# A change to a kernel

A Trainium2 kernel in raw Bass. Each change is traced through the code before it is run; then its result is given, and at the end why.

## The inputs

The reference program's inputs, by name, type and shape:

~~~text
L0_attn_x: float32 [2, 2048, 256]
L0_attn_cos: float32 [512, 128]
L0_attn_sin: float32 [512, 128]
L0_attn_Wq: float32 [256, 1024]
L0_attn_Wk: float32 [256, 3072]
L0_attn_Wv: float32 [256, 3072]
L0_attn_Wb: float32 [256, 24]
L0_attn_Wa: float32 [256, 8]
L0_attn_A_log: float32 [8]
L0_attn_dt_bias: float32 [8]
L0_attn_conv_q: float32 [1024, 4]
L0_attn_conv_k: float32 [3072, 4]
L0_attn_conv_v: float32 [3072, 4]
L0_attn_Wg: float32 [256, 1024]
L0_attn_rms_weight: float32 [128]
L0_attn_Wo: float32 [1024, 256]
L0_ffn_gate_w: float32 [8, 256]
L0_ffn_gate_b: float32 [8]
L0_ffn_up_w: float32 [8, 816, 256]
L0_ffn_up_b: float32 [8, 816]
L0_ffn_gp_w: float32 [8, 816, 256]
L0_ffn_gp_b: float32 [8, 816]
L0_ffn_down_w: float32 [8, 256, 816]
L0_ffn_down_b: float32 [8, 256]
~~~

## The kernel

This version passes the check below. Parts that the changes do not touch are left out, as marked.

~~~python
from contextlib import ExitStack
import numpy as np
import concourse.bass as bass
from concourse import mybir
F32 = mybir.dt.float32
F16 = mybir.dt.float16
BF16 = mybir.dt.bfloat16
U16 = mybir.dt.uint16
U32 = mybir.dt.uint32
I32 = mybir.dt.int32
ALU = mybir.AluOpType
ACT = mybir.ActivationFunctionType
AX = mybir.AxisListType
P = 128
B, T, D = 2, 2048, 256
KT = D // P
H, NH, DH = 8, 3, 128
TAPS = 4
CH = 32
UN = 8
TB = CH * UN
NTB = T // TB
NIT = B * H * NTB
XW = T + TAPS
PW = TB + TAPS - 1
NTILE = 2 * NH + 2
NCONV = NTILE - 1
HC = NTILE * DH
LEVELS = 7
E, F = 8, 816
FT = -(-F // P)
FP = FT * P
NTT = B * T // P
NB = B * T // 512
QUARTER = KT * FP // 4
NPIECE = 12 * E
# ... lines 37 to 42 stand in the diff
R_KQ = 4
R_V = 2
R_ROWS = 4
R_INV = 4
R_GATE = 4
R_SQ = 1
R_LEV = 1
R_W = 3
R_RAW = 2
R_PACC = 2
R_O = 2
STAGES = 8
WR = 3
MASKED = -30000.0
EPS_K, EPS_RMS, EPS_LN = 1e-6, 1e-5, 1e-5
def constants():
    p = np.arange(P)
    j, t = p // CH, p % CH
    o = 4 * t + j
    before = (o[:, None] < o[None, :]) & (j[:, None] < NH)
# ... lines 63 to 67 left out
        later, earlier = o[:, None], o[None, :]
# ... lines 69 to 76 left out
    c = np.concatenate([ident, neg, later_t, upto_t, ones, same, (p[:, None] < p[None, :]).astype(np.float32),
                        np.broadcast_to(row.astype(np.float32), (P, row.size))], 1)
# ... lines 79 to 81 left out
def half(t, l, later):
# ... lines 83 to 91 left out
def at_least(eng, sem, value):
    if isinstance(value, int) and value <= 0:
        return
    eng.wait_ge(sem, value)
def build(nc, x_t, x_rows, w_all, w_z, conv_w, a_log, dt_bias, rms_w, w_o, consts, masks,
          gate_w, gate_b, up_w, up_b, gp_w, gp_b, down_w, down_b, out):
    x_slots = nc.dram_tensor("x_slots", (E * B * T, D), F32).ap()
    y_slots = nc.dram_tensor("y_slots", (NSLOT * TS, D), F32).ap()
# ... lines 100 to 102 left out
    w_dram = nc.dram_tensor("w_parts_scratch", (H, P, 2 * KT * HC), U16).ap()
    ctx = ExitStack()
    with ctx:
        def sem(name):
            return ctx.enter_context(nc.semaphore(name))
        attention_scope = ExitStack()
        scope = attention_scope
        def sb(name, shape, dt):
            return scope.enter_context(nc.sbuf_tensor(name, shape, dt))
        bank = [ctx.enter_context(nc.psum_tensor(f"bank{i}", [P, 512], F32)) for i in range(8)]
# ... lines 113 to 115 left out
        conv_sb = sb("conv_sb", [P, H, NCONV, TAPS], F32)
# ... lines 117 to 125 left out
        no_rows = sb("no_rows", [P, 2 * D], F32)
        with ExitStack() as setup_scope:
# ... lines 128 to 136 left out
            beta = sb("beta", [P, B * H, T // CH], F32)
            g_full = sb("g_full", [P, B * H, T // CH], F32)
            work_a = sb("work_a", [P, B * H, T // CH], F32)
            work_b = sb("work_b", [P, B * H, T // CH], F32)
            g_hi = sb("g_hi", [P, B * H, T // CH], BF16)
            alog_sb = sb("alog_sb", [96, H], F32)
            dt_sb = sb("dt_sb", [96, H], F32)
            consts_in, x_in, z_in, small_in, x_split_a, x_split_b = map(
                sem, ("consts_in", "x_in", "z_in", "small_in", "x_highs", "x_lows"))
# ... lines 146 to 152 left out
            with nc.Block() as block:
                @block.sync
                def _(sp):
                    sp.dma_start(x_stage[:].rearrange("p a b c -> p (a b c)"), x_t).then_inc(x_in, 16)
# ... lines 157 to 169 left out
                    for h in range(H):
                        sp.wait_ge(w_low, h + 1)
                        sp.dma_start(w_dram[h], w_pair[h % WR][:].rearrange("p a b c -> p (a b c)")).then_inc(w_stored[h % WR], 16)
                        if h + WR < H:
                            load_head(h + WR)
                    for i in range(WR):
                        sp.wait_ge(w_stored[i], 16 * len(range(i, H, WR)))
                    sp.wait_ge(x_stored, 16)
                @block.gpsimd
                def _(pool):
                    for h in range(H):
                        pool.wait_ge(w_high, h + 1)
                        nc.gpsimd.tensor_tensor(w_pair[h % WR][:, 1].bitcast(BF16), w_stage[:, h % WR],
                                                w_pair[h % WR][:, 0].bitcast(F16), ALU.subtract).then_inc(w_low, 1)
                @block.scalar
                def _(act):
                    def weight_high(h):
# ... lines 187 to 189 left out
                        nc.scalar.activation(w_pair[h % WR][:, 0].bitcast(F16), w_stage[:, h % WR], ACT.Copy).then_inc(w_high, 1)
                    act.wait_ge(z_in, 16)
                    nc.scalar.activation(wz_parts[:, 0].bitcast(F16), wz_stage[:], ACT.Copy).then_inc(wz_high, 1)
                    act.wait_ge(x_in, 16)
                    for k in range(KT):
                        nc.scalar.activation(x_parts[:, 0, k].bitcast(F16), x_stage[:, k], ACT.Copy).then_inc(x_split_a, 1)
                    act.wait_ge(small_in, 64)
                    nc.scalar.activation(alog_sb[:], alog_sb[:], ACT.Exp).then_inc(ac, 1)
                    nc.scalar.activation(neg_rms[:], rms_raw[:], ACT.Copy, scale=-1.0)
# ... lines 199 to 201 left out
                    nc.scalar.activation(beta[0:96], work_a[0:96], ACT.Exp).then_inc(ac, 1)
# ... lines 203 to 206 left out
                    nc.scalar.activation(work_a[0:96], work_a[0:96], ACT.Exp, scale=-1.0).then_inc(ac, 1)
# ... lines 208 to 210 left out
                    for i in range(6):
                        act.wait_ge(cum_done, i + 1)
                        kind, half = i // 2, i % 2
# ... lines 214 to 219 left out
                def _(pe):
                    pe.wait_ge(x_split_b, KT)
                    pe.wait_ge(wz_low, 1)
                    for i in range(NB):
                        b, c0 = i // (NB // B), TAPS - 1 + (i % (NB // B)) * 512
                        first = True
                        for k in range(KT):
                            for wp, xp in ((0, 0), (0, 1), (1, 0)):
# ... lines 228 to 231 left out
                                first = False
# ... lines 233 to 235 left out
                    for i in range(6):
                        kind, half = i // 2, i % 2
                        w = (laterb, uptob, onesb)[kind]
                        rhs = g_parts[0:96, half * (NIT // 2):(half + 1) * (NIT // 2), :].rearrange("p a b -> p (a b)")
                        nc.tensor.matmul(bank[i][:], w[0:96, :], rhs, start=True, stop=True).then_inc(cum_done, 1)
                @block.vector
                def _(dve):
                    v = nc.vector
                    dve.wait_ge(wz_high, 1)
                    v.tensor_tensor(wz_parts[:, 1].bitcast(BF16), wz_stage[:], wz_parts[:, 0].bitcast(F16),
                                    ALU.subtract).then_inc(wz_low, 1)
                    for k in range(KT):
                        dve.wait_ge(x_split_a, k + 1)
                        v.tensor_tensor(x_parts[:, 1, k].bitcast(BF16), x_stage[:, k], x_parts[:, 0, k].bitcast(F16),
                                        ALU.subtract).then_inc(x_split_b, 1)
# ... lines 251 to 260 left out
                    for i in range(NB):
                        dve.wait_ge(zp_done, i + 1)
                        v.tensor_copy(z_t[:, i * 512:(i + 1) * 512], bank[i][0:32, :]).then_inc(zt_done, 1)
# ... lines 264 to 274 left out
                    v.tensor_scalar(beta[0:96], beta[0:96], 1.0, None, ALU.add).then_inc(dv, 1)
# ... lines 276 to 288 left out
                    v.tensor_tensor(work_a[0:96], work_a[0:96], work_b[0:96], ALU.add).then_inc(dv, 1)
# ... lines 290 to 296 left out
                    v.tensor_scalar(g_full[0:96], g_full[0:96], -1.0, None, ALU.mult).then_inc(dv, 1)
# ... lines 298 to 304 left out
                    v.tensor_tensor(gf[0:96], gf[0:96], gh[0:96], ALU.subtract).then_inc(dv, 1)
# ... lines 306 to 309 left out
                    v.tensor_tensor(gp[64:96], gf[64:96], gh[64:96], ALU.subtract).then_inc(dv, 1)
# ... lines 311 to 314 left out
                    v.tensor_scalar(tables[:, :, 2, :], tables[:, :, 2, :], -1.0, None, ALU.mult).then_inc(dv, 1)
                    dve.wait_ge(dv, 13)
                    v.memset(tables[:, ::NTB, 2:4, 0:1], 0.0)
        with ExitStack() as loop_scope:
# ... lines 319 to 343 left out
            first = [sb(f"first{g}", [P, 4, P], F16) for g in range(2)]
# ... lines 345 to 376 left out
            class Count:
                def __init__(self, name, order):
                    self.sem, self.order, self.places = sem(name), order, [key for key, _ in order]
                def upto(self, key, n):
                    place = self.places.index(key)
                    slot = n + self.order[place][1]
                    return 1 + sum(min(max(slot - s + (i < place), 0), NIT) for i, (_, s) in enumerate(self.order))
            def done(eng, count, key, n, *more):
                if n >= 0:
                    eng.wait_ge(count.sem, count.upto(max((key,) + more, key=lambda k: count.upto(k, NIT // 2)), n))
# ... lines 387 to 487 left out
            with nc.Block() as block:
# ... lines 489 to 545 left out
                def _(pe):
                    mm = nc.tensor.matmul
                    @at_stage
                    def project(c, k):
# ... lines 550 to 557 left out
                        first = True
                        for kt in range(KT):
                            for wp, xp in ((0, 0), (0, 1), (1, 0)):
# ... lines 561 to 564 left out
                                first = False
# ... lines 566 to 783 left out
                def _(act):
# ... lines 785 to 855 left out
                    def keep_w(c, k):
                        done(act, sol_made, c, k.n)
                        a(w_sol[k.i % R_W][:, c], chain(k), ACT.Copy).then_inc(sol_kept.sem, 1)
# ... lines 859 to 870 left out
                    def var_root(k):
                        act.wait_ge(var_ln_made, k.n + 1)
                        at_least(act, scaled, k.n)
                        a(rstd[:], ln_v[:], ACT.Exp, scale=-0.5).then_inc(rstd_made, 1)
# ... lines 875 to 938 left out
                def _(dve):
# ... lines 940 to 953 left out
                    def tap(c, i, k):
                        at = CHANNELS.index(c)
# ... lines 956 to 960 left out
                        v.scalar_tensor_tensor(acc, bank[at % 2][:, i:i + TB], conv_sb[:, k.h, c, i:i + 1], acc, ALU.mult,
                                               ALU.add).then_inc(tap_step.sem if i < TAPS - 1 else tapped.sem, 1)
                    @at_stage
                    def small_sq(k):
                        done(dve, rows_made, "norms", k.n)
                        v.tensor_scalar(k_sq[k.i % 2][0:96], ROWS[0:96, 0:UN], EPS_K, None, ALU.add).then_inc(rows_kept.sem, 1)
                    @at_stage
                    def small_r(k):
                        done(dve, rows_kept, "norms", k.n)
                        v.reciprocal(r2[k.i % 2][:], k_sq[k.i % 2][:]).then_inc(small_step.sem, 1)
                    @at_stage
                    def small_c(k):
                        done(dve, small_step, "reciprocal", k.n)
                        v.tensor_tensor(c_n[k.i % 2][:], r2[k.i % 2][:], tables[:, k.place, 0, :], ALU.mult)
                        v.tensor_tensor(c_k[k.i % 2][:], r2[k.i % 2][:], tables[:, k.place, 1, :], ALU.mult).then_inc(small_step.sem, 1)
# ... lines 976 to 988 left out
                    def first_level(g, k):
                        done(dve, high_made, g, k.n)
                        v.tensor_tensor(half(first[g][:], 0, 1), half(n_high[k.i % 2][g][:], 0, 1),
                                        half(mask4(0), 0, 1), ALU.mult).then_inc(first_made.sem, 1)
# ... lines 993 to 1013 left out
                    def keep_fix(g, k):
                        done(dve, x_made, ("fix", g), k.n)
                        v.scalar_tensor_tensor(inv_t[k.i % R_INV][:, 4 * g:4 * g + 4].rearrange("p a b -> p (a b)"),
                                               invt[k.i % R_LEV][g][:].rearrange("p a b -> p (a b)"), 2.0, LEVX[:],
                                               ALU.mult, ALU.add).then_inc(x_kept.sem, 1)
                    @at_stage
                    def right_side(c, k):
# ... lines 1021 to 1023 left out
                        v.scalar_tensor_tensor(rhs[k.i % 2][:], chain(k), tables[:, k.place, 2, c:c + 1],
                                               v_rows[k.i % R_ROWS][:, c], ALU.mult, ALU.add).then_inc(rhs_made.sem, 1)
# ... lines 1026 to 1032 left out
                    def sum_squares(k):
# ... lines 1034 to 1036 left out
                        v.scalar_tensor_tensor(v_sum[:], o_sum[:], 1.0 / (EPS_RMS * DH * DH), ROWS[:, 0:2], ALU.mult, ALU.add)\
                            .then_inc(rows_kept.sem, 1)
                    @at_stage
                    def gated_outputs(k):
# ... lines 1041 to 1043 left out
                        v.scalar_tensor_tensor(y_buf[k.i % 2][:], ROWS[:, 0:TB], neg_rms[:, 0:1], gate[k.i % R_GATE][:],
                                               ALU.mult, ALU.mult).then_inc(rows_kept.sem, 1)
# ... lines 1046 to 1109 left out
                def _(pool):
                    tt = nc.gpsimd.tensor_tensor
                    @at_stage
                    def g_rows(k):
                        done(pool, tt_made, "decays", k.n - 1)
                        tt(g_upto[:], g_parts[0:96, k.place, :, None].broadcast_to([96, UN, CH]),
                           uptob[0:96, None, 0:CH].broadcast_to([96, UN, CH]), ALU.mult).then_inc(g_made, 1)
                    @at_stage
                    def spread_decay(g, k):
                        done(pool, tt_kept, "decays", k.n)
                        done(pool, rows_kept, ("gram", g), k.n - 1)
                        tt(decay[:, 4 * g:4 * g + 4], decay_tok[:, 4 * g:4 * g + 4, None, :].broadcast_to([P, 4, 4, CH]),
                           cst[:, C_SAME].rearrange("p (o a b) -> p o a b", o=1, a=4).broadcast_to([P, 4, 4, CH]), ALU.add)\
                            .then_inc(spread.sem, 1)
                    @at_stage
                    def square(k):
# ... lines 1126 to 1128 left out
                        tt(squares[k.i % R_SQ][:], keys, keys, ALU.mult).then_inc(squared, 1)
                    @at_stage
                    def square_q(k):
# ... lines 1132 to 1134 left out
                        tt(q_sq[k.i % R_GATE][:], queries, queries, ALU.mult).then_inc(q_squared, 1)
                    @at_stage
                    def tap(c, i, k):
                        acc, src = pool_acc[turn_of(c, k, ON_POOL, R_PACC)][:], raw_in[turn_of(c, k, ON_POOL, R_RAW)][:, i:i + TB]
                        if i == 0:
                            done(pool, silu_done, *before(c, k, ON_POOL, R_PACC))
                            done(pool, raw_kept, c, k.n)
                            nc.gpsimd.tensor_scalar(acc, src, conv_sb[:, k.h, c, 0:1], None, ALU.mult).then_inc(pool_step.sem, 1)
                            return
                        at = TAPS * len(ON_POOL) * k.n + TAPS * ON_POOL.index(c) + i
                        done(pool, pool_step, (c, i - 1), k.n)
                        nc.gpsimd.tensor_scalar(tap_now[:], src, conv_sb[:, k.h, c, i:i + 1], None, ALU.mult).then_inc(scaled_tap, 1)
                        pool.wait_ge(scaled_tap, at - at // TAPS)
                        tt(acc, tap_now[:], acc, ALU.add).then_inc(pool_step.sem if i < TAPS - 1 else pool_tapped.sem, 1)
                    @at_stage
                    def minus_one(g, k):
                        done(pool, rows_kept, ("gram", g), k.n)
                        tt(n_t[g][:], n_t[g][:], cst[:, C_ID, None, :].broadcast_to([P, 4, P]), ALU.subtract)\
                            .then_inc(minus_made.sem, 1)
                    @at_stage
                    def low(g, k):
                        done(pool, high_made, g, k.n)
                        done(pool, tt_made, ("residual", g), k.n - 1)
                        tt(n_low[g][:], n_t[g][:], n_high[k.i % 2][g][:], ALU.subtract).then_inc(low_made.sem, 1)
                    @at_stage
                    def scale_outputs(k):
                        pool.wait_ge(rstd_made, k.n + 1)
                        done(pool, rows_made, "outputs", k.n - 1)
                        tt(o_norm[:], o_rows[k.i % R_O][:], rstd[:, :, None].broadcast_to([P, 2, P]), ALU.mult).then_inc(scaled, 1)
                    @at_stage
                    def piece(k):
                        e, c = k.tb, k.i % (B * H) - 1
# ... lines 1167 to 1175 left out
                        tt(e_pair[i][:, 1].bitcast(BF16), e_raw[i][:], e_pair[i][:, 0].bitcast(F16), ALU.subtract).then_inc(e_low, 1)
# ... lines 1177 to 1182 left out
                        square(k[0])
                        g_rows(k[0])
                        spread_decay(0, k[0])
                        spread_decay(1, k[0])
                        minus_one(0, k[0])
                        minus_one(1, k[0])
                        tap(6, 0, k[0])
                        tap(6, 1, k[0])
                        low(0, k[0])
                        square_q(k[1])
                    run_bodies(body)
        attention_scope.close()
        experts(nc, ctx, bank, y_dram, e_dram, x_slots, y_slots, x_rows, w_o, consts, gate_w, gate_b, up_w, up_b, gp_w, gp_b,
                down_w, down_b, out)
def experts(nc, ctx, bank, y_dram, e_dram, x_slots, y_slots, x_rows, w_o, consts, gate_w, gate_b, up_w, up_b, gp_w, gp_b,
            down_w, down_b, out):
    def sem(name):
# ... lines 1200 to 1210 stand in the diff
    mv = sb("mv", [P, NTT, 2], F32)
    sd = sb("sd", [P, NTT], F32)
    rs = sb("rs", [P, NTT], F32)
    eps_ln = sb("eps_ln", [P, 1], F32)
    idf = sb("idf", [P, P], F32)
    gw = sb("gw", [P, KT, E], F32)
    gb = sb("gb", [P, E], F32)
    rank = sb("rank", [P, R_END], F32)
    beforeb = sb("beforeb", [P, P], BF16)
    onesb2 = sb("onesb2", [P, P], BF16)
    logits = sb("logits", [P, NTT, E], F32)
    prob = sb("prob", [P, GRP, E], F32)
    tmp = sb("tmp", [P, GRP, E], F32)
    zmax = sb("zmax", [P, GRP], F32)
    zsum = sb("zsum", [P, GRP], F32)
    top = sb("top", [P, GRP, 8], F32)
    topi = sb("topi", [P, GRP, 8], U32)
    topf = sb("topf", [P, GRP, 8], F32)
    idx = sb("idx", [P, E], F32)
    sel = sb("sel", [P, 2, GRP, E], F32)
    either = sb("either", [P, GRP, E], BF16)
    ranks = sb("ranks", [P, GRP, E], F32)
    slot_f = sb("slot_f", [P, 2, NTT], F32)
    slot = sb("slot", [P, 2, NTT], U32)
    share = sb("share", [P, 2, NTT], F32)
    base = [sb(f"base{i}", [P, E], F32) for i in range(2)]
    counts = sb("counts", [P, E], F32)
    over = sb("over", [P, E, 16], F32)
    tiles = sb("tiles", [P, E], F32)
    upto_e = sb("upto_e", [P, E, E], F32)
    ends = sb("ends", [P, E], F32)
    passed = sb("passed", [P, NSLOT, E], F32)
    skipped = sb("skipped", [P, NSLOT, E], F32)
    tile_e = sb("tile_e", [P, NSLOT], F32)
    tile_s = sb("tile_s", [P, NSLOT], F32)
    tile_r = sb("tile_r", [P, NSLOT], F32)
    plan = sb("plan", [1, 2, NSLOT], I32)
    starts = sb("starts", [P, E], F32)
    shift = sb("shift", [P, E], F32)
    jump = sb("jump", [P, E], F32)
    jumps = sb("jumps", [P, 2 * NTT, E - 1], F32)
# ... lines 1252 to 1258 stand in the diff
    sd_made = sem("sd_made")
    consts_b = sem("consts_b")
    rt, exped, r_top, ranked, slotted, scattered, based, planned = map(sem, (
        "route_step", "route_exp", "route_top", "ranked", "slotted", "scattered", "based", "planned"))
    RSTEPS = 17
    with nc.Block() as block:
        @block.sync
        def _(sp):
            for dst, src in ((wo[:].rearrange("p a b -> p (a b)"), w_o), (idf[:], consts[:, 0:P]),
                             (gw[:].rearrange("p a b -> p (a b)"), gate_w), (gb[:], gate_b),
                             (rank[:], consts[:, 6 * P:6 * P + R_END])):
# ... lines 1270 to 1281 stand in the diff
            nc.gpsimd.iota(topi[:, 0, :], pattern=[[1, E]], base=0, channel_multiplier=0).then_inc(idx_set, 1)
            pool.wait_ge(idx_set, 2)
# ... lines 1284 to 1290 stand in the diff
                            in_=x2[:, i], in_offset=None).then_inc(scattered, 16)
            pool.wait_ge(scattered, 16 * 2 * NTT)
        @block.scalar
        def _(act):
            act.wait_ge(idx_set, 2)
# ... lines 1296 to 1364 stand in the diff
            v = nc.vector
            def scale_rows(i):
                dve.wait_ge(sd_made, i + 1)
                v.reciprocal(rs[:, i:i + 1], sd[:, i:i + 1]).then_inc(rs_made, 1)
# ... lines 1369 to 1419 stand in the diff
            dve.wait_ge(idx_set, 3)
# ... lines 1421 to 1439 stand in the diff
            v.tensor_tensor(counts[:], base[NG % 2][:], rank[:, R_BASE:R_BASE + E], ALU.subtract).then_inc(planned, 1)
            dve.wait_ge(planned, 1)
            v.tensor_tensor(over[:], counts[:, :, None].broadcast_to([P, E, 16]),
                            rank[:, None, R_STEP:R_STEP + 16].broadcast_to([P, E, 16]), ALU.is_gt).then_inc(planned, 1)
            dve.wait_ge(planned, 2)
            v.tensor_reduce(tiles[:], over[:], AX.X, ALU.add).then_inc(planned, 1)
            dve.wait_ge(planned, 3)
            v.tensor_tensor(upto_e[:], rank[:, R_TRI:R_TRI + E * E].rearrange("p (a b) -> p a b", a=E),
                            tiles[:, None, :].broadcast_to([P, E, E]), ALU.mult).then_inc(planned, 1)
            dve.wait_ge(planned, 4)
            v.tensor_reduce(ends[:], upto_e[:], AX.X, ALU.add).then_inc(planned, 1)
            dve.wait_ge(planned, 5)
            v.tensor_tensor(passed[:], rank[:, R_TILE:R_TILE + NSLOT, None].broadcast_to([P, NSLOT, E]),
                            ends[:, None, :].broadcast_to([P, NSLOT, E]), ALU.is_ge).then_inc(planned, 1)
            dve.wait_ge(planned, 6)
            v.tensor_reduce(tile_e[:], passed[:], AX.X, ALU.add).then_inc(planned, 1)
            v.tensor_tensor(skipped[:], passed[:], tiles[:, None, :].broadcast_to([P, NSLOT, E]), ALU.mult).then_inc(planned, 1)
            dve.wait_ge(planned, 8)
            v.tensor_reduce(tile_s[:], skipped[:], AX.X, ALU.add).then_inc(planned, 1)
            v.tensor_scalar(tile_e[:], tile_e[:], float(E - 1), None, ALU.min).then_inc(planned, 1)
            dve.wait_ge(planned, 10)
            v.tensor_tensor(tile_s[:], rank[:, R_TILE:R_TILE + NSLOT], tile_s[:], ALU.subtract).then_inc(planned, 1)
            v.tensor_scalar(tile_r[:], tile_e[:], float(B * T), None, ALU.mult).then_inc(planned, 1)
            dve.wait_ge(planned, 12)
            v.scalar_tensor_tensor(tile_r[:], tile_s[:], float(TS), tile_r[:], ALU.mult, ALU.add).then_inc(planned, 1)
# ... lines 1465 to 1471 left out
    rows = [sb(f"rows{i}", [P, NS, D], F32) for i in range(2)]
# ... lines 1473 to 1478 left out
    y_sb = [sb(f"y_sb{i}", [P, NS, D], F32) for i in range(2)]
    w_in = [[sem(f"ew_in{k}_{i}") for i in range(2)] for k in range(3)]
    b_in = [sem("bias_in0"), sem("bias_in1")]
    x_in = [sem("rows_in0"), sem("rows_in1")]
# ... lines 1483 to 1491 left out
    with nc.Block() as block:
        @block.sync
        def _(sp):
            def load_rows(j):
# ... lines 1496 to 1498 left out
                sp.dma_start(rows[j % 2][:], x_slots[bass.ds(row, TS), :].rearrange("(s p) d -> p s d", p=P))\
                    .then_inc(x_in[j % 2], 16)
            for j in range(NSLOT):
# ... lines 1502 to 1511 left out
                for k in range(3):
                    if j >= 2:
                        if k == 0:
                            sp.wait_ge(gates, FT * (j - 1))
                        elif k == 2:
# ... lines 1517 to 1520 left out
        def _(pe):
            mm = nc.tensor.matmul
            def turn(j):
                pe.wait_ge(x_in[j % 2], 16 * (j // 2 + 1))
                if j:
                    pe.wait_ge(x_lo, j)
                for s in range(NS):
                    for k in range(KT):
                        last = nc.tensor.transpose(bank[6][:, k * TS + s * P:k * TS + (s + 1) * P],
                                                   rows[j % 2][:, s, k * P:(k + 1) * P], idf[:])
                last.then_inc(x_turned, 1)
            def up_gate(j):
                x = xp[j % 2]
                pe.wait_ge(x_lo, j + 1)
                for f in range(FT):
# ... lines 1536 to 1538 left out
                    for k in range(2):
# ... lines 1540 to 1542 left out
                        dst = bank[n % 4][:, k * TS:(k + 1) * TS]
                        for kt in range(KT):
                            cols = slice(kt * FP + f * P, kt * FP + (f + 1) * P)
                            hi, lo = w[:, 0, cols].bitcast(F16), w[:, 1, cols].bitcast(BF16)
                            mm(dst, hi, x[:, 0, kt].bitcast(F16), start=(kt == 0), stop=False)
                            mm(dst, hi, x[:, 1, kt].bitcast(BF16), start=False, stop=False)
                            last = mm(dst, lo, x[:, 0, kt].bitcast(F16), start=False, stop=(kt == KT - 1))
# ... lines 1550 to 1552 left out
            def down(j):
# ... lines 1554 to 1560 left out
                for s in range(NS):
                    dst = bank[5][:, s * D:(s + 1) * D]
                    for f in range(FT):
                        hi, lo = w[:, 0, f * D:(f + 1) * D].bitcast(F16), w[:, 1, f * D:(f + 1) * D].bitcast(BF16)
                        h, hl = h_hi[j % 2][:, f, s * P:(s + 1) * P], h_lo[j % 2][:, f, s * P:(s + 1) * P]
                        mm(dst, h, hi, start=(f == 0), stop=False)
                        mm(dst, h, lo, start=False, stop=False)
                        last = mm(dst, hl, hi, start=False, stop=(f == FT - 1))
# ... lines 1569 to 1577 left out
        def _(act):
            a = nc.scalar.activation
            def split_rows(j):
# ... lines 1581 to 1583 left out
                a(xp[j % 2][:, 0].bitcast(F16), bank[6][:].rearrange("p (k t) -> p k t", k=KT), ACT.Copy).then_inc(x_hi, 1)
            def silu(j, p):
# ... lines 1586 to 1595 left out
                a(h_hi[j % 2][0:rows_, 2 * p:2 * p + n], h_sb[p % 2][0:rows_, 0:n], ACT.Copy).then_inc(h_high, 1)
            def keep_y(j):
# ... lines 1598 to 1600 left out
                a(y_sb[j % 2][:], bank[5][:].rearrange("p (s d) -> p s d", s=NS), ACT.Copy).then_inc(y_kept, 1)
# ... lines 1602 to 1627 left out
        def _(dve):
# ... lines 1629 to 1636 left out
            def split_rows(j):
                dve.wait_ge(x_hi, j + 1)
                v.tensor_tensor(xp[j % 2][:, 1].bitcast(BF16), bank[6][:].rearrange("p (k t) -> p k t", k=KT),
                                xp[j % 2][:, 0].bitcast(F16), ALU.subtract).then_inc(x_lo, 1)
            def low(j, p):
                rows_, n = pair(p)
                dve.wait_ge(h_high, HALF * j + p + 1)
                v.tensor_tensor(h_lo[j % 2][0:rows_, 2 * p:2 * p + n], h_sb[p % 2][0:rows_, 0:n],
                                h_hi[j % 2][0:rows_, 2 * p:2 * p + n], ALU.subtract).then_inc(h_low, 1)
            split_rows(0)
            split_rows(1)
            def y_rows():
                flat = slot_f[:].rearrange("p c t -> p (c t)")
                v.tensor_tensor(starts[:], ends[:], tiles[:], ALU.subtract).then_inc(y_step, 1)
                v.tensor_tensor(jumps[:], flat[:, :, None].broadcast_to([P, 2 * NTT, E - 1]),
                                rank[:, None, R_BASE + 1:R_BASE + E].broadcast_to([P, 2 * NTT, E - 1]), ALU.is_ge).then_inc(y_step, 1)
# ... lines 1653 to 1656 left out
                v.tensor_tensor(jump[:, 1:E], shift[:, 1:E], shift[:, 0:E - 1], ALU.subtract).then_inc(y_step, 1)
# ... lines 1658 to 1661 left out
                v.tensor_reduce(moved[:], jumps[:], AX.X, ALU.add).then_inc(y_step, 1)
                dve.wait_ge(y_step, 6)
                v.tensor_tensor(moved[:], moved[:], flat, ALU.add).then_inc(y_step, 1)
                dve.wait_ge(y_step, 7)
                v.tensor_copy(y_row[:].rearrange("p c t -> p (c t)"), moved[:])
            for j in range(NSLOT):
# ... lines 1668 to 1670 left out
                for f in range(FT):
# ... lines 1672 to 1675 left out
                    v.scalar_tensor_tensor(prod[p % 2][0:height(f), f % 2],
                                           bank[n % 4][0:height(f), TS:2 * TS],
                                           bias[j % 2][0:height(f), 1, f:f + 1], u_sb[p % 2][0:height(f), f % 2],
                                           ALU.add, ALU.mult).then_inc(prods, 1)
# ... lines 1680 to 1693 left out
    with nc.Block() as block:
# ... lines 1695 to 1704 left out
        def _(sp):
# ... lines 1706 to 1708 left out
            for i in range(2):
                sp.wait_ge(f_out[i], 16 * (NTT // 2))
# ... lines 1711 to 1716 left out
        def _(dve):
            v = nc.vector
            def scale_rows(i):
                dve.wait_ge(f_sd, i + 1)
                v.reciprocal(rs[:, i:i + 1], sd[:, i:i + 1]).then_inc(f_rs, 1)
                dve.wait_ge(f_rs, i + 1)
                if i >= 2:
                    dve.wait_ge(f_out[i % 2], 16 * (i // 2))
                v.tensor_scalar(o_buf[i % 2][:], x2[:, i], mv[:, i, 0:1], rs[:, i:i + 1], ALU.subtract, ALU.mult)\
                    .then_inc(f_made, 1)
            for i in range(NTT):
                dve.wait_ge(y_got[i % YR], 32 * (i // YR + 1))
                v.scalar_tensor_tensor(x2[:, i], y_one[i % YR][:], share[:, 0, i:i + 1], x2[:, i], ALU.mult, ALU.add).then_inc(f_one, 1)
                dve.wait_ge(f_one, i + 1)
                v.scalar_tensor_tensor(x2[:, i], y_two[i % YR][:], share[:, 1, i:i + 1], x2[:, i], ALU.mult, ALU.add).then_inc(f_two, 1)
# ... lines 1732 to 1784 left out
~~~

## The check

Each version is built for the chip and then run in the instruction-level simulator with its race detector on. The run must end, and the outputs must be finite and agree with the reference within bounds. A version can fail by a data race, a semaphore race, a deadlock, NaN or inf, wrong values, a read of memory that it has not written, or a refusal by the build. The simulator fills memory that was never written with NaN and refuses most reads of bytes that still belong to an earlier tile.

## Change 1, to the kernel above

~~~diff
--- before.py
+++ after.py
@@ -37,6 +37,8 @@
 TS = 256
 NSLOT = (2 * B * T + E * (TS - 1)) // TS
 GRP = 8
+GROUPS = ((0, 8), (8, 8), (16, 8), (24, 4), (28, 4))
+ROW_BUFS = 4
 CHANNELS = (1, 2, 3, 0, 4, 5, 6, 7)
 ON_POOL = (6,)
 ON_DVE = tuple(c for c in CHANNELS[:7] if c not in ON_POOL)
@@ -1200,11 +1202,12 @@
         return ctx.enter_context(nc.semaphore(name))
     def sb(name, shape, dt):
         return ctx.enter_context(nc.sbuf_tensor(name, shape, dt))
-    NG = NTT // GRP
+    NG = len(GROUPS)
+    PROJ, SCORE = (bank[0], bank[1], bank[4]), (bank[5], bank[7])
     wo = sb("wo", [P, H, D], F32)
     x2 = sb("x2", [P, NTT, D], F32)
-    y_in = [sb(f"y_in{i}", [P, H, P], F32) for i in range(2)]
-    x_in_b = [sb(f"x_in{i}", [P, D], F32) for i in range(2)]
+    y_in = [sb(f"y_in{i}", [P, H, P], F32) for i in range(ROW_BUFS)]
+    x_in_b = [sb(f"x_in{i}", [P, D], F32) for i in range(ROW_BUFS)]
     xr = [sb(f"xr{i}", [P, D], F32) for i in range(2)]
     x2t = [sb(f"x2t{i}", [P, KT, P], F32) for i in range(2)]
     stats = sb("stats", [P, 6], F32)
@@ -1252,7 +1255,7 @@
     moved = sb("moved", [P, 2 * NTT], F32)
     y_row = sb("y_row", [P, 2, NTT], U32)
     b_small = sem("b_small")
-    y_ld = [sem("y_ld0"), sem("y_ld1")]
+    y_ld = [sem(f"y_ld{i}") for i in range(ROW_BUFS)]
     (outp, added, st_made, ag_made, rs_made, x2_made, x2_turn, x2t_kept, logit, logit_kept) = map(sem, (
         "outp", "added", "st_made", "ag_made", "rs_made", "x2_made", "x2_turn", "x2t_kept", "logit", "logit_kept"))
     idx_set = sem("idx_set")
@@ -1270,12 +1273,12 @@
                 sp.dma_start(dst, src).then_inc(b_small, 16)
             yv = y_dram.rearrange("(t b h) p c -> b t p h c", b=B, h=H)
             for i in range(NTT):
-                b, tb, half = i // (NTT // B), (i % (NTT // B)) // 2, i % 2
-                if i >= 2:
-                    sp.wait_ge(outp, i - 1)
-                    sp.wait_ge(added, i - 1)
-                sp.dma_start(y_in[i % 2][:], yv[b, tb, :, :, half * P:(half + 1) * P]).then_inc(y_ld[i % 2], 16)
-                sp.dma_start(x_in_b[i % 2][:], x_rows[i * P:(i + 1) * P, :]).then_inc(y_ld[i % 2], 16)
+                b, tb, half, r = i // (NTT // B), (i % (NTT // B)) // 2, i % 2, i % ROW_BUFS
+                if i >= ROW_BUFS:
+                    sp.wait_ge(outp, i - ROW_BUFS + 1)
+                    sp.wait_ge(added, i - ROW_BUFS + 1)
+                sp.dma_start(y_in[r][:], yv[b, tb, :, :, half * P:(half + 1) * P]).then_inc(y_ld[r], 16)
+                sp.dma_start(x_in_b[r][:], x_rows[i * P:(i + 1) * P, :]).then_inc(y_ld[r], 16)
         @block.gpsimd
         def _(pool):
             nc.gpsimd.memset(eps_ln[:], EPS_LN).then_inc(idx_set, 1)
@@ -1284,7 +1287,7 @@
             nc.gpsimd.tensor_copy(idx[:], topi[:, 0, :]).then_inc(idx_set, 1)
             for g in range(NG):
                 pool.wait_ge(slotted, g + 1)
-                for i in range(g * GRP, (g + 1) * GRP):
+                for i in range(GROUPS[g][0], sum(GROUPS[g])):
                     for c in range(2):
                         nc.gpsimd.indirect_dma_start(
                             out=x_slots, out_offset=bass.IndirectOffsetOnAxis(ap=slot[:, c, i:i + 1], axis=0),
@@ -1296,69 +1299,81 @@
             def deviation(i):
                 act.wait_ge(ag_made, i + 1)
                 nc.scalar.activation(sd[:, i:i + 1], mv[:, i, 1:2], ACT.Sqrt, bias=eps_ln[:, 0:1]).then_inc(sd_made, 1)
-            def probabilities(g):
-                act.wait_ge(rt, RSTEPS * g + 3)
-                nc.scalar.activation(prob[:], tmp[:], ACT.Exp).then_inc(exped, 1)
-            deviation(0)
-            for i in range(NTT):
-                if i + 1 < NTT:
-                    deviation(i + 1)
+            def keep_turned(i):
                 act.wait_ge(x2_turn, i + 1)
                 if i >= 2:
                     act.wait_ge(logit, i - 1)
                 nc.scalar.activation(x2t[i % 2][:].rearrange("p a b -> p (a b)"), bank[2 + i % 2][:, 0:D], ACT.Copy).then_inc(x2t_kept, 1)
+            def keep_logits(i):
                 act.wait_ge(logit, i + 1)
-                nc.scalar.activation(logits[:, i], bank[4 + i % 2][:, 0:E], ACT.Copy).then_inc(logit_kept, 1)
-                if i % GRP == 1 and i > GRP:
-                    probabilities(i // GRP - 1)
+                nc.scalar.activation(logits[:, i], SCORE[i % 2][:, 0:E], ACT.Copy).then_inc(logit_kept, 1)
+            def probabilities(g):
+                n = GROUPS[g][1]
+                act.wait_ge(rt, RSTEPS * g + 3)
+                nc.scalar.activation(prob[:, 0:n], tmp[:, 0:n], ACT.Exp).then_inc(exped, 1)
+            for i in range(NTT):
+                deviation(i)
+                keep_turned(i)
+                if i:
+                    keep_logits(i - 1)
+                for g, (first, n) in enumerate(GROUPS):
+                    if i == first + n + 1:
+                        probabilities(g)
+            keep_logits(NTT - 1)
             probabilities(NG - 1)
         @block.tensor
         def _(pe):
             mm = nc.tensor.matmul
             def project(i):
-                pe.wait_ge(y_ld[i % 2], 32 * (i // 2 + 1))
+                pe.wait_ge(y_ld[i % ROW_BUFS], 32 * (i // ROW_BUFS + 1))
                 if i == 0:
                     pe.wait_ge(b_small, 80)
-                if i >= 2:
-                    pe.wait_ge(added, i - 1)
+                if i >= 3:
+                    pe.wait_ge(added, i - 2)
                 for h in range(H):
-                    last = mm(bank[i % 2][:, 0:D], y_in[i % 2][:, h], wo[:, h], start=(h == 0), stop=(h == H - 1))
+                    last = mm(PROJ[i % 3][:, 0:D], y_in[i % ROW_BUFS][:, h], wo[:, h], start=(h == 0), stop=(h == H - 1))
                 last.then_inc(outp, 1)
-            def route(i):
+            def turn_row(i):
                 pe.wait_ge(x2_made, i + 1)
                 if i >= 2:
                     pe.wait_ge(x2t_kept, i - 1)
                 for k in range(KT):
                     last = nc.tensor.transpose(bank[2 + i % 2][:, k * P:(k + 1) * P], x2[:, i, k * P:(k + 1) * P], idf[:])
                 last.then_inc(x2_turn, 1)
+            def score(i):
                 pe.wait_ge(x2t_kept, i + 1)
                 if i >= 2:
                     pe.wait_ge(logit_kept, i - 1)
                 for k in range(KT):
-                    last = mm(bank[4 + i % 2][:, 0:E], x2t[i % 2][:, k], gw[:, k], start=(k == 0), stop=(k == KT - 1))
+                    last = mm(SCORE[i % 2][:, 0:E], x2t[i % 2][:, k], gw[:, k], start=(k == 0), stop=(k == KT - 1))
                 last.then_inc(logit, 1)
             def count(g):
+                n = GROUPS[g][1]
                 pe.wait_ge(consts_b, 2)
                 pe.wait_ge(rt, RSTEPS * g + 12)
                 if g:
                     pe.wait_ge(based, g)
                     pe.wait_ge(slotted, g)
-                flat = either[:].rearrange("p a b -> p (a b)")
-                mm(bank[6][:, 0:GRP * E], beforeb[:], flat, start=True, stop=False)
-                for t in range(GRP - 1):
-                    n = GRP - 1 - t
-                    mm(bank[6][:, (t + 1) * E:GRP * E], onesb2[:], either[:, t, None, :].broadcast_to([P, n, E]),
-                       start=False, stop=(t == GRP - 2))
-                for t in range(GRP):
-                    last = mm(bank[7][:, 0:E], onesb2[:], either[:, t], start=(t == 0), stop=(t == GRP - 1))
+                flat = either[:, 0:n].rearrange("p a b -> p (a b)")
+                mm(bank[6][:, 0:n * E], beforeb[:], flat, start=True, stop=False)
+                for t in range(n - 1):
+                    m = n - 1 - t
+                    mm(bank[6][:, (t + 1) * E:n * E], onesb2[:], either[:, t, None, :].broadcast_to([P, m, E]),
+                       start=False, stop=(t == n - 2))
+                for t in range(n):
+                    last = mm(bank[6][:, GRP * E:(GRP + 1) * E], onesb2[:], either[:, t], start=(t == 0), stop=(t == n - 1))
                 last.then_inc(ranked, 1)
             project(0)
             for i in range(NTT):
                 if i + 1 < NTT:
                     project(i + 1)
-                route(i)
-                if i % GRP == 2 and i > GRP:
-                    count(i // GRP - 1)
+                turn_row(i)
+                if i:
+                    score(i - 1)
+                for g, (first, n) in enumerate(GROUPS):
+                    if i == first + n + 2:
+                        count(g)
+            score(NTT - 1)
             count(NG - 1)
         @block.vector
         def _(dve):
@@ -1369,51 +1384,55 @@
                 dve.wait_ge(rs_made, i + 1)
                 v.tensor_scalar(x2[:, i], xr[i % 2][:], mv[:, i, 0:1], rs[:, i:i + 1], ALU.subtract, ALU.mult)\
                     .then_inc(x2_made, 1)
+            def step(g, ins, value):
+                ins.then_inc(rt, 1)
+                dve.wait_ge(rt, RSTEPS * g + value)
+            def shares(g):
+                first, n = GROUPS[g]
+                lg = logits[:, first:first + n]
+                dve.wait_ge(logit_kept, first + n)
+                step(g, v.tensor_tensor(lg, lg, gb[:, None, :].broadcast_to([P, n, E]), ALU.add), 1)
+                step(g, v.tensor_reduce(zmax[:, 0:n], lg, AX.X, ALU.max), 2)
+                step(g, v.tensor_tensor(tmp[:, 0:n], lg, zmax[:, 0:n, None].broadcast_to([P, n, E]), ALU.subtract), 3)
+                dve.wait_ge(exped, g + 1)
+                step(g, v.tensor_reduce(zsum[:, 0:n], prob[:, 0:n], AX.X, ALU.add), 4)
+                step(g, v.reciprocal(zsum[:, 0:n], zsum[:, 0:n]), 5)
+                step(g, v.tensor_tensor(prob[:, 0:n], prob[:, 0:n], zsum[:, 0:n, None].broadcast_to([P, n, E]), ALU.mult), 6)
+                for i in range(n):
+                    v.max(top[:, i], prob[:, i]).then_inc(r_top, 1)
             def pick(g):
-                def step(ins, value):
-                    ins.then_inc(rt, 1)
-                    dve.wait_ge(rt, RSTEPS * g + value)
-                lg = logits[:, g * GRP:(g + 1) * GRP]
-                dve.wait_ge(logit_kept, (g + 1) * GRP)
-                step(v.tensor_tensor(lg, lg, gb[:, None, :].broadcast_to([P, GRP, E]), ALU.add), 1)
-                step(v.tensor_reduce(zmax[:], lg, AX.X, ALU.max), 2)
-                step(v.tensor_tensor(tmp[:], lg, zmax[:, :, None].broadcast_to([P, GRP, E]), ALU.subtract), 3)
-                dve.wait_ge(exped, g + 1)
-                step(v.tensor_reduce(zsum[:], prob[:], AX.X, ALU.add), 4)
-                step(v.reciprocal(zsum[:], zsum[:]), 5)
-                step(v.tensor_tensor(prob[:], prob[:], zsum[:, :, None].broadcast_to([P, GRP, E]), ALU.mult), 6)
-                for i in range(GRP):
-                    v.max(top[:, i], prob[:, i]).then_inc(r_top, 1)
-                dve.wait_ge(r_top, 2 * GRP * g + GRP)
-                for i in range(GRP):
+                first, n = GROUPS[g]
+                dve.wait_ge(r_top, 2 * first + n)
+                for i in range(n):
                     v.max_index(topi[:, i], top[:, i], prob[:, i]).then_inc(r_top, 1)
-                dve.wait_ge(r_top, 2 * GRP * (g + 1))
-                step(v.tensor_copy(topf[:], topi[:]), 7)
-                ib = idx[:, None, :].broadcast_to([P, GRP, E])
-                sh = share[:, :, g * GRP:(g + 1) * GRP]
+                dve.wait_ge(r_top, 2 * (first + n))
+                step(g, v.tensor_copy(topf[:, 0:n], topi[:, 0:n]), 7)
+                ib = idx[:, None, :].broadcast_to([P, n, E])
+                sh = share[:, :, first:first + n]
                 if g:
                     dve.wait_ge(ranked, g)
-                v.tensor_tensor(sel[:, 0], ib, topf[:, :, 0:1].broadcast_to([P, GRP, E]), ALU.is_equal).then_inc(rt, 1)
-                v.tensor_tensor(sel[:, 1], ib, topf[:, :, 1:2].broadcast_to([P, GRP, E]), ALU.is_equal).then_inc(rt, 1)
-                step(v.tensor_tensor(zsum[:], top[:, :, 0], top[:, :, 1], ALU.add), 10)
-                v.tensor_scalar(zsum[:], zsum[:], 1e-20, None, ALU.add).then_inc(rt, 1)
-                step(v.tensor_tensor(either[:], sel[:, 0], sel[:, 1], ALU.add), 12)
-                step(v.reciprocal(zsum[:], zsum[:]), 13)
-                v.tensor_tensor(sh, top[:, :, 0:2].rearrange("p t c -> p c t"),
-                                zsum[:, None, :].broadcast_to([P, 2, GRP]), ALU.mult).then_inc(rt, 1)
+                v.tensor_tensor(sel[:, 0, 0:n], ib, topf[:, 0:n, 0:1].broadcast_to([P, n, E]), ALU.is_equal).then_inc(rt, 1)
+                v.tensor_tensor(sel[:, 1, 0:n], ib, topf[:, 0:n, 1:2].broadcast_to([P, n, E]), ALU.is_equal).then_inc(rt, 1)
+                step(g, v.tensor_tensor(zsum[:, 0:n], top[:, 0:n, 0], top[:, 0:n, 1], ALU.add), 10)
+                v.tensor_scalar(zsum[:, 0:n], zsum[:, 0:n], 1e-20, None, ALU.add).then_inc(rt, 1)
+                step(g, v.tensor_tensor(either[:, 0:n], sel[:, 0, 0:n], sel[:, 1, 0:n], ALU.add), 12)
+                step(g, v.reciprocal(zsum[:, 0:n], zsum[:, 0:n]), 13)
+                v.tensor_tensor(sh, top[:, 0:n, 0:2].rearrange("p t c -> p c t"),
+                                zsum[:, None, 0:n].broadcast_to([P, 2, n]), ALU.mult).then_inc(rt, 1)
             def place(g):
+                first, n = GROUPS[g]
                 dve.wait_ge(ranked, g + 1)
                 dve.wait_ge(rt, RSTEPS * g + 14)
                 at = base[g % 2]
-                v.tensor_tensor(ranks[:], bank[6][:, 0:GRP * E].rearrange("p (t e) -> p t e", e=E),
-                                at[:, None, :].broadcast_to([P, GRP, E]), ALU.add).then_inc(rt, 1)
-                v.tensor_tensor(base[1 - g % 2][:], at[:], bank[7][:, 0:E], ALU.add).then_inc(based, 1)
+                v.tensor_tensor(ranks[:, 0:n], bank[6][:, 0:n * E].rearrange("p (t e) -> p t e", e=E),
+                                at[:, None, :].broadcast_to([P, n, E]), ALU.add).then_inc(rt, 1)
+                v.tensor_tensor(base[1 - g % 2][:], at[:], bank[6][:, GRP * E:(GRP + 1) * E], ALU.add).then_inc(based, 1)
                 dve.wait_ge(rt, RSTEPS * g + 15)
-                v.tensor_tensor(sel[:], sel[:], ranks[:, None].broadcast_to([P, 2, GRP, E]), ALU.mult).then_inc(rt, 1)
+                v.tensor_tensor(sel[:, :, 0:n], sel[:, :, 0:n], ranks[:, None, 0:n].broadcast_to([P, 2, n, E]), ALU.mult).then_inc(rt, 1)
                 dve.wait_ge(rt, RSTEPS * g + 16)
-                v.tensor_reduce(slot_f[:, :, g * GRP:(g + 1) * GRP], sel[:], AX.X, ALU.add).then_inc(rt, 1)
+                v.tensor_reduce(slot_f[:, :, first:first + n], sel[:, :, 0:n], AX.X, ALU.add).then_inc(rt, 1)
                 dve.wait_ge(rt, RSTEPS * g + 17)
-                v.tensor_copy(slot[:, :, g * GRP:(g + 1) * GRP], slot_f[:, :, g * GRP:(g + 1) * GRP]).then_inc(slotted, 1)
+                v.tensor_copy(slot[:, :, first:first + n], slot_f[:, :, first:first + n]).then_inc(slotted, 1)
             dve.wait_ge(b_small, 80)
             v.tensor_copy(beforeb[:], rank[:, R_BEFORE:R_BEFORE + P]).then_inc(consts_b, 1)
             v.memset(onesb2[:], 1.0).then_inc(consts_b, 1)
@@ -1421,19 +1440,21 @@
             v.tensor_copy(base[0][:], rank[:, R_BASE:R_BASE + E])
             for i in range(NTT):
                 dve.wait_ge(outp, i + 1)
-                dve.wait_ge(y_ld[i % 2], 32 * (i // 2 + 1))
-                v.tensor_tensor(xr[i % 2][:], bank[i % 2][:, 0:D], x_in_b[i % 2][:], ALU.add).then_inc(added, 1)
+                dve.wait_ge(y_ld[i % ROW_BUFS], 32 * (i // ROW_BUFS + 1))
+                v.tensor_tensor(xr[i % 2][:], PROJ[i % 3][:, 0:D], x_in_b[i % ROW_BUFS][:], ALU.add).then_inc(added, 1)
                 dve.wait_ge(added, i + 1)
                 v.bn_stats(stats[:], xr[i % 2][:]).then_inc(st_made, 1)
                 dve.wait_ge(st_made, i + 1)
                 v.bn_aggr(mv[:, i], stats[:]).then_inc(ag_made, 1)
-                if i:
-                    scale_rows(i - 1)
-                if i % GRP == 2 and i > GRP:
-                    pick(i // GRP - 1)
-                if i % GRP == 4 and i > GRP:
-                    place(i // GRP - 1)
-            scale_rows(NTT - 1)
+                scale_rows(i)
+                for g, (first, n) in enumerate(GROUPS):
+                    if i == first + n + 1:
+                        shares(g)
+                    elif i == first + n + 2:
+                        pick(g)
+                    elif i == first + n + 3:
+                        place(g)
+            shares(NG - 1)
             pick(NG - 1)
             place(NG - 1)
             dve.wait_ge(based, NG)
~~~

### Trace

1. The diff, hunk by hunk.
 - Constants: `GROUPS` = (0,8),(8,8),(16,8),(24,4),(28,4), and `ROW_BUFS = 4`.
 - Buffers: `NG` becomes 5. `PROJ` is banks 0, 1, 4 and `SCORE` is banks 5, 7. `y_in` and `x_in_b` go from 2 to 4 copies.
 - Semaphores: `y_ld` goes from 2 to 4.
 - SP: loads run four deep, with slot `i % 4` and waits on `outp` and `added`.
 - Pool: the scatter range comes from `GROUPS`.
 - ACT: the loop is split into `deviation`, `keep_turned`, `keep_logits`, `probabilities`. `exped`, `prob` and `tmp` are used in part.
 - PE: `project` uses three banks, `route` becomes `turn_row` and `score`, and `count` puts its totals in bank 6 columns 64..71.
 - DVE: `shares` is split from `pick`, `place` reads bank 6 only, and `scale_rows(i)` is in the same trip. Slices are `0:n` or `first:first+n`.

2. Constants by hand. NTT = 2*2048/128 = 32. The groups cover 8+8+8+4+4 = 32 rows with no gap, and each n is at most `GRP` = 8, so all scratch tiles are large enough. The scatter ranges 0..7, 8..15, 16..23, 24..27, 28..31 issue 64 DMAs, and `pool.wait_ge(scattered, 16 * 2 * NTT)` still matches.

3. Space. `y_in` is 8*128*4 = 4096 B a copy and `x_in_b` is 1024 B, so growth is 10 KiB a partition. These are allocated after `attention_scope.close()`. The large printed tiles are `x2` 32 KiB, `wo` 8 KiB and `y_in` 16 KiB. The expert weight parts are allocated in lines left out, so a total cannot be formed. Two semaphores are added to a total that is not fully printed; the Trainium skill's overview page gives 256 per core.

4. SP ring. At i=4, r=0: the waits are `outp` >= 1 and `added` >= 1, meaning row 0 is projected and added. At i=17: both >= 14, so row 13, slot 1, is consumed. At i=31: both >= 28, row 27, slot 3. Readers wait `32 * (i // ROW_BUFS + 1)`: 32 at i=0, 160 at i=17, 256 at i=31. Could the two DMAs of a later row meet the wait early? The next pair on that semaphore is issued only after both readers of the slot finished, so only the full 32 of the current pair can meet it.

5. `PROJ`. `project(3)` writes bank 0 and waits `added` >= 1, so row 0 was read. `project(31)` writes bank 1 and waits `added` >= 29, so row 28 (28%3=1) was read. `project(2)` waits on no `added`: bank 4 has no earlier user in this block. DVE waits `outp` >= i+1 before reading. Nobody else uses banks 0, 1, 4 here, since the scores moved to 5 and 7.

6. Turn banks and `x2t`. `turn_row(i)` waits `x2t_kept` >= i-1, so row i-2 has left bank 2+i%2. `keep_turned(i)` waits `x2_turn` >= i+1 and `logit` >= i-1, so `score(i-2)` has finished with `x2t[i % 2]`. `score(i)` waits `x2t_kept` >= i+1, and `logit_kept` >= i-1 frees `SCORE[i % 2]`. Each bank is thus never shared in time by two engines.

7. Can the new queue orders form a cycle? Take trip i in the middle.
 - DVE adds row i (PE issued `project(i)` in trip i-1), does the statistics, then `scale_rows(i)` waits `sd_made` >= i+1. ACT's `deviation(i)` opens its trip i and needs only `ag_made` >= i+1, already incremented by DVE.
 - PE then turns row i. ACT runs `keep_turned(i)`, which needs `logit` >= i-1, given by `score(i-2)` in PE trip i-1. PE's `score(i-1)` needs `x2t_kept` >= i from ACT trip i-1, and `logit_kept` >= i-2 likewise. ACT's `keep_logits(i-1)` then gets `logit` >= i.
 - PE's `project(i+1)` waits `added` >= i-1, behind DVE. No cycle in the row pipeline.

8. Group trips, g=0. At i=9 `shares(0)` waits `logit_kept` >= 8, from ACT trip 8. It raises `rt` to 3 and waits `exped` >= 1. ACT in trip 9 reaches `probabilities(0)` after `keep_turned(9)` and `keep_logits(8)`; these need `x2_made` >= 10, done before `shares` in DVE trip 9, and `score(8)` in PE trip 9. At i=10 `pick(0)` raises `rt` to 14, and PE trip 10 runs `count(0)` on `rt` >= 12 after `score(9)`. At i=11 `place(0)` waits `ranked` >= 1; DVE's row 11 needs `project(11)`, issued before `count(0)` in PE trip 10, and ACT's trip 10 needs `score(9)`, also before it.
 Last groups: g=3 runs `shares` at 29, `pick` and `count` at 30, `place` at 31. g=4 would be at 33, outside the loop, and is run by the tails. `keep_logits(31)` and `score(31)` precede `probabilities(4)` and `count(4)`, so `logit_kept` reaches 32 for `shares(4)`. `count(4)` needs `based` and `slotted` >= 4, from `place(3)` in trip 31.

9. Counts of `rt`: 6 in `shares`, then 7, then 8, 9, 10, then 11, 12, 13, 14, then 15, 16, 17, so 17 = `RSTEPS`. Every group ends `place` before the next `shares`, so no value interleaves. `r_top` for g=3: before it, 48; four maxes reach 52 = 2*24+4; four index ops reach 56 = 2*28. For g=4 the values are 60 and 64. They agree.

10. Bank 6 holds two accumulation groups. Does the second `start=True` harm the ranks? The PSUM page states that it clears the bits of the bank, not the data, and the harm falls on a group still open. The rank group has stopped: n=8 ends at t=6, n=4 at t=2. Afterwards no matmul adds to columns 0..63. The totals occupy 64..71, and rank columns run to 64 or 32, so they are disjoint. Inside the rank group, `(t+1)*E : n*E` is m*E columns, matching the broadcast rhs; the `beforeb` matmul wrote all n*E columns first. The totals accumulate over n rows with `start=(t == 0)`.

11. PE against DVE on bank 6. `place(g)` waits `ranked` >= g+1, incremented by the last totals matmul; the Trainium skill's TensorE page has matmuls complete in program order, so the ranks are in too. `count(g+1)` waits `based` >= g+1 and `slotted` >= g+1. The rank read feeds `slotted` through `rt`, and the totals read gives `based`. Both reads are finished.

12. `base` parity with an odd NG. g=4 reads `base[0]` and writes `base[1 - 0]` = `base[1]`; `counts` reads `base[NG % 2]` = `base[1]`, after `dve.wait_ge(based, NG)`. `place(g+1)` reading what `place(g)` wrote is ordered through PE's `based` wait and `ranked`.

13. Scratch between split parts. `prob` must live from `shares` to `pick`: ACT next writes it at `rt` >= 17(g+1)+3, after `max_index` was waited through `r_top`. `tmp` is rewritten only after `exped`. `either` is rewritten after `ranked` >= g. `zsum` is read by the share product at `rt` 14, waited in `place` before the next `shares`. Rows n..7 hold old values when n=4, but every read is cut to `0:n`.

14. DVE same-engine hazards: `scale_rows(i)` reads `xr` after `added` was waited, `mv` after `sd_made` (which follows `ag_made`), `rs` after `rs_made`. The add of row i+1 writes the other `xr` buffer. `stats` for i+1 is written well after `bn_aggr(i)`, whose completion `sd_made` implies.

15. Operands. `sel[:, :, 0:n]` and `ranks[:, None, 0:n]` have three free dims, as many as the full slices had. `either[:, 0:n]` flattens contiguously. Each `place` op has one PSUM input and one SBUF input, within the rule of one PSUM tensor input.

16. Scatter reads: `x2[:, i]` is complete before `slotted`, through `x2_made`, the turn, the score, `logit_kept` and DVE. `slot` columns written later are disjoint from those the DMAs read.

17. Weighing. No fault was found. The riskiest new access is the second group in bank 6 beside the ranks; it closes because the rank group has stopped and because `pe.wait_ge(based, g)` and `pe.wait_ge(slotted, g)` hold back the next count. What remains open is the unprinted space and semaphore totals. The forecast is a pass.

Verdict before the run: it passes the check (chance of passing: 91 in 100).

### Result

The version passed the check. It also gave the right result on a Trainium2 chip.

## Why change 1 passed

A near version failed with a data race:

~~~text
PsumBankConflict: PSUM bank conflict (core 0): Activation READ(bank5) and the earlier PE WRITE(bank5) both use PSUM bank 5, partitions 0-31, and nothing orders them: the earlier instruction is PE instruction #37102 and engine Activation is only synchronized with PE instructions through #37100.
Prior Instruction I-100481 :  PE Matmult out=[dt.float32@bank5_set+8:[[512, 128], [1, 8]]] in=[dt.float32@gw_set+8:[[16, 128], [1, 8]], dt.float32@x2t1_set+128:[[256, 128], [1, 128]]] start_tensor_calc=False stop_tensor_calc=True tile_size=(128, 128) tile_position=(0, 0)  update:S[logit]++1
[cut]
~~~

From that version to this one:

~~~diff
--- before.py
+++ after.py
@@ -1204,5 +1204,5 @@
         return ctx.enter_context(nc.sbuf_tensor(name, shape, dt))
     NG = len(GROUPS)
-    PROJ = (bank[0], bank[1], bank[4])
+    PROJ, SCORE = (bank[0], bank[1], bank[4]), (bank[5], bank[7])
     wo = sb("wo", [P, H, D], F32)
     x2 = sb("x2", [P, NTT, D], F32)
@@ -1307,5 +1307,5 @@
             def keep_logits(i):
                 act.wait_ge(logit, i + 1)
-                nc.scalar.activation(logits[:, i], bank[5][:, (i % 2) * E:(i % 2 + 1) * E], ACT.Copy).then_inc(logit_kept, 1)
+                nc.scalar.activation(logits[:, i], SCORE[i % 2][:, 0:E], ACT.Copy).then_inc(logit_kept, 1)
             def probabilities(g):
                 n = GROUPS[g][1]
@@ -1346,5 +1346,5 @@
                     pe.wait_ge(logit_kept, i - 1)
                 for k in range(KT):
-                    last = mm(bank[5][:, (i % 2) * E:(i % 2 + 1) * E], x2t[i % 2][:, k], gw[:, k], start=(k == 0), stop=(k == KT - 1))
+                    last = mm(SCORE[i % 2][:, 0:E], x2t[i % 2][:, k], gw[:, k], start=(k == 0), stop=(k == KT - 1))
                 last.then_inc(logit, 1)
             def count(g):
@@ -1362,5 +1362,5 @@
                        start=False, stop=(t == n - 2))
                 for t in range(n):
-                    last = mm(bank[7][:, 0:E], onesb2[:], either[:, t], start=(t == 0), stop=(t == n - 1))
+                    last = mm(bank[6][:, GRP * E:(GRP + 1) * E], onesb2[:], either[:, t], start=(t == 0), stop=(t == n - 1))
                 last.then_inc(ranked, 1)
             project(0)
@@ -1427,5 +1427,5 @@
                 v.tensor_tensor(ranks[:, 0:n], bank[6][:, 0:n * E].rearrange("p (t e) -> p t e", e=E),
                                 at[:, None, :].broadcast_to([P, n, E]), ALU.add).then_inc(rt, 1)
-                v.tensor_tensor(base[1 - g % 2][:], at[:], bank[7][:, 0:E], ALU.add).then_inc(based, 1)
+                v.tensor_tensor(base[1 - g % 2][:], at[:], bank[6][:, GRP * E:(GRP + 1) * E], ALU.add).then_inc(based, 1)
                 dve.wait_ge(rt, RSTEPS * g + 15)
                 v.tensor_tensor(sel[:, :, 0:n], sel[:, :, 0:n], ranks[:, None, 0:n].broadcast_to([P, 2, n, E]), ALU.mult).then_inc(rt, 1)
~~~

The easiest place to break is the score tail. `score(30)` is PE's last call in its last trip, and `score(31)` follows with no project or transpose between. `score(31)` waits only for `x2t_kept` >= 32 and `logit_kept` >= 30, while ACT issues `keep_logits(30)` after `keep_turned(31)`. So nothing orders the read of row 30 with the write of row 31.

In the near version both rows used bank 5, at columns 0..7 and 8..15. The message fits: the PE write is `bank5_set+8` with `x2t1_set`, an odd row, stop matmul #37102, and Activation is synchronized only through #37100. If only PE's matmuls are numbered here, that is the end of `score(30)`, so the pair is likely `keep_logits(30)` and `score(31)`. In earlier trips the next `turn_row` waits through `x2_made` and `sd_made` for an ACT `deviation` queued after that read, which orders the pair.

Here `SCORE[i % 2]` puts row 30 in bank 5 and row 31 in bank 7, and `pe.wait_ge(logit_kept, i - 1)` covers row 29, bank 7's last user. Bank 7 is free because the totals moved to bank 6 columns 64..71, after the rank group stopped and behind the `based` and `slotted` waits. The deciding rule, a PSUM page's: different columns of one bank × quadrant still collide.

The trace in hindsight. The forecast was right. Step 6 decided it: two score banks, each freed by `logit_kept`. It did not single out the tail, where the wait on row i-2 alone would not suffice for one shared bank; step 7 took only a middle trip.

Step 7 is false in "`logit_kept` >= i-2 likewise": that count comes from `keep_logits(i-3)` in ACT trip i-2, not i-1; the absence of a cycle stands. Step 15 is false in "Each `place` op has one PSUM input and one SBUF input": only two of its five ops read PSUM. Step 1 is loose in "`exped`, `prob` and `tmp` are used in part": only the tiles `prob` and `tmp` are sliced, while `exped` is a semaphore raised once a group as before.

Step 3 left the space total and the semaphore total open on left-out lines; the pass settles that both fit.

To carry over. When a pipeline alternates PSUM results under a wait that frees only row i-2, check that consecutive rows lie in different banks, not just different columns, and trace the calls after the loop, where the waits of intervening work are absent.
